# A change to a kernel

A Trainium2 kernel in raw Bass. Each change is traced through the code before it is run; then its result is given, and at the end why.

## The inputs

From the reference program:

~~~python
kernel_name = 'mk_adj_resnorm_d4_adj_r2_21c3e9'
~~~

The reference program's inputs, by name, type and shape:

~~~text
x: float32 [8192, 128]
adj: int32 [8192, 8192]
L0_gnn_a: float32 [256, 1]
L1_gnn_W_fc: float32 [128, 128]
L1_gnn_b_fc: float32 [128]
L1_gnn_w_att: float32 [256]
L1_gnn_b_att: float32 []
L2_gnn_W_w: float32 [128, 128]
L2_gnn_W_b: float32 [128]
L2_gnn_a: float32 [256, 1]
L3_gnn_W: float32 [128, 128]
L3_gnn_a: float32 [256, 1]
~~~

## The kernel

This version passes the check below. Parts that the changes do not touch are left out, as marked.

~~~python
from contextlib import ExitStack
import concourse.bass as bass
from concourse import mybir
P = 128
D = 128
TILES = 4
W = TILES * P
CHUNKS = 8
PB = 2 * CHUNKS
PCOLS = PB * P
RING = 8
QB = 4
QUADS = PB // QB
LAYERS = 4
AHEAD = 1
SLOPE = [0.01, None, 0.2, 0.2]
EPS = 1e-5
KAPPA = 8.0
CAP = 78.0
VC = D + 1
DL = D - 1
ALU = mybir.AluOpType
ACT = mybir.ActivationFunctionType
AX = mybir.AxisListType
# ... lines 25 to 30 left out
RMAX = bass.bass_isa.ReduceOp.max
class Chain:
    def __init__(self, engine, semaphore):
        self.engine, self.semaphore, self.at = engine, semaphore, 0
    def then(self, instruction):
        instruction.then_inc(self.semaphore, 1)
        self.at = self.at + 1
        self.engine.wait_ge(self.semaphore, self.at)
def gat4(nc, x, adj, a0, w1, b1, a1, w2, b2, a2, w3, a3, out):
    N = x.shape[0]
    NB = N // P
    S = NB // TILES
    PARTS = NB // PB
    NC = NB // 2
    TAIL = [6, 6, 6, 9]
    with ExitStack() as ctx:
        def sb(name, shape, dt, stack=ctx):
            return stack.enter_context(nc.sbuf_tensor(name, shape, dt))
        def sem(name):
            return ctx.enter_context(nc.semaphore(name))
        X = sb("X", [P, NB, D], F32)
        w_rows = sb("w_rows", [P, 2, W], F32)
        mask = sb("mask", [P, PARTS, TILES * PCOLS], U8)
        ident = sb("ident", [P, P], F32)
        ones = sb("ones", [P, P], F32)
        zeros = sb("zeros", [P, W], BF16)
        Wl = {1: sb("W1", [P, D], F32), 2: sb("W2", [P, D], F32), 3: sb("W3", [P, D], F32)}
        acol = {l: sb(f"acol{l}", [P, 2], F32) for l in (1, 2, 3)}
        arows = {l: sb(f"arows{l}", [P, 2, D], F32) for l in (1, 2, 3)}
        Wnat = {l: sb(f"Wnat{l}", [P, VC], F32) for l in (1, 2, 3)}
        bias_rows = {1: sb("bias1", [P, D], F32), 2: sb("bias2", [P, D], F32)}
        bcol = sb("bcol", [P, 1], F32)
        bdot = sb("bdot", [P, 2], F32)
        beta = sb("beta", [P, 1], F32)
        scores = sb("scores", [P, NB, 2], F32)
        tcol = sb("tcol", [P, NB], F32)
        wcol = sb("wcol", [P, NB], F32)
        w_diag = sb("w_diag", [P, TILES, P], F32)
        tpart = sb("tpart", [P, 1], F32)
        tmax = sb("tmax", [P, 1], F32)
        sbias = sb("sbias", [P, 1], F32)
        ccol = sb("ccol", [P, NB], F32)
        vcol = sb("vcol", [P, NB], F32)
        xsums = sb("xsums", [P, TILES, D], F32)
        xtot = sb("xtot", [P, 1], F32)
        xrows = sb("xrows", [P, P], F32)
        mean = sb("mean", [P, D], F32)
        flag = sb("flag", [P, TILES], F32)
        den = sb("den", [P, TILES], F32)
        rinv = sb("rinv", [P, TILES], F32)
        G = sb("G", [P, TILES, D], F32)
        Z = sb("Z", [P, TILES, D], F32)
        stats = sb("stats", [P, TILES, 6], F32)
        mv = sb("mv", [P, TILES, 2], F32)
        spread = sb("spread", [P, TILES], F32)
        minus = sb("minus", [P, TILES], F32)
        power = sb("power", [P, TILES], F32)
        rstd = sb("rstd", [P, TILES], F32)
        shift = sb("shift", [P, TILES], F32)
        Xnew = sb("Xnew", [P, TILES, D], F32)
        aggr = sb("aggr", [P, W], F32)
        with ExitStack() as stack:
            pair = sb("pair", [P, RING, 2, W], F32, stack)
            y = sb("y", [P, NB, VC], F32, stack)
            arows[0] = sb("arows0", [P, 2, D], F32, stack)
            avec = sb("avec", [P, 2, P], F32, stack)
            WT = sb("WT", [P, D], F32, stack)
            bcols = sb("bcols", [P, P], F32, stack)
            adj_in = sb("adj_in", [P, TILES, PCOLS], I32, stack)
            bytes_in = sb("bytes_in", [P, TILES, PCOLS], U8, stack)
        with ExitStack() as stack:
            bits_r = sb("bits_r", [P, RING, 2, W], F32R, stack)
            y1_r = sb("y1_r", [P, NB, 2, D], F32R, stack)
            y1_raw = sb("y1_raw", [P, 2, TILES, D], F32, stack)
        full = sb("full", [P, RING, W], F32)
        split = sb("split", [P, RING, W], F32)
# ... lines 107 to 110 left out
        y_split_raw = sb("y_split_raw", [P, 2, 2, D], F32)
        ps = ctx.enter_context(nc.psum_tensor("ps", [P, 8, 512], F32))
        scratch = nc.dram_tensor("mask_scratch", (S, PARTS, P, TILES * PCOLS), U8, kind="Internal").ap()
# ... lines 114 to 121 left out
        fills_made = sem("fills_made")
# ... lines 123 to 133 left out
        piece_kept = sem("piece_kept")
# ... lines 135 to 160 left out
        xrows_made = sem("xrows_made")
        mean_summed = sem("mean_summed")
        mean_kept = sem("mean_kept")
        y_full_made = sem("y_full_made")
        y_raw_made = sem("y_raw_made")
        y_high_made = sem("y_high_made")
        y0_made = sem("y0_made")
        y0_more = sem("y0_more")
        y_made = sem("y_made")
        s_scored = sem("s_scored")
        w_asked = sem("w_asked")
        w_made = sem("w_made")
        diag_made = sem("diag_made")
        w_spread = sem("w_spread")
        w_kept = sem("w_kept")
        vec_step = sem("vec_step")
        dve_waited = sem("dve_waited")
        act_waited = sem("act_waited")
        sp_waited = sem("sp_waited")
        x_v = x.rearrange("(c p b) d -> p c (b d)", p=P, b=QB)
        out_v = out.rearrange("(s p b) d -> s p (b d)", p=P, b=QB)
        adj_v = adj.rearrange("(s p b) (m j) -> s b m p j", p=P, b=QB, m=PARTS)
        words = mask[:, :, :].bitcast(I32)
        halves = mask[:, :, :].rearrange("p m (t w) -> p m t w", t=TILES).bitcast(U16)
        quads = mask[:, :, :].rearrange("p m (t c i b) -> p m t c i b", t=TILES, c=QUADS, b=QB)
        bytes32 = bytes_in[:, :, :].bitcast(F32)
        def sums0(slot):
            return ps[:, bass.ds(2 * slot, 2), :].rearrange("p k (t e) -> p (k t) e", t=2)
        def sumsT(slot):
            return ps[:, bass.ds(slot, 1), :].rearrange("p k i -> p (k i)")
        NAT = ps[:, 2:4, :].rearrange("p k (t e) -> p (k t) e", t=2)
        X_SUM = ps[:, 3, 0:1]
        MEAN_BANK = 0
        HAS_S = (0, 2, 3)
        s_before = {l: sum(S for k in HAS_S if k < l) for l in range(LAYERS)}
        def natural(l, slot):
            return sums0(slot) if l == 0 else NAT
        def w_bank(s):
            return 1 if isinstance(s, int) and s == 0 else 4
        def w_sums(l, s):
            if l == 0:
                return ps[:, w_bank(s), :]
            return ps[:, bass.ds(6 + s % 2, 1), :].rearrange("p a i -> p (a i)")
        def w_count(l, s):
            return s_before[l] + s
        def split_count(l, s, c):
            return ((l - 2) * S + s) * NC + c
        def y_count(l, q):
            return (l - 1) * S + q
        block = ctx.enter_context(nc.Block())
        @block.sync
        def _(sp):
            def load_piece(s, m, t):
                g = s * PARTS + m
                if not (isinstance(g, int) and g == 0):
                    if t == TILES - 1:
                        sp.wait_ge(piece_signed, g)
                    else:
                        sp.wait_ge(piece_compared, (g - 1) * (TILES - 1) + t + 1)
                sp.dma_start(adj_in[:, t, :], adj_v[s, t, m]).then_inc(adj_loaded[t], 16)
# ... lines 221 to 224 left out
            for t in range(TILES):
                load_piece(0, 0, t)
            def superblock0(s, last):
                for m in range(PARTS):
                    for t in range(TILES):
                        if m + 1 < PARTS:
                            load_piece(s, m + 1, t)
                        elif not last:
                            load_piece(s + 1, 0, t)
                    sp.wait_ge(piece_kept, TILES * (s * PARTS + m + 1))
                    sp.sem_inc(sp_waited, 1)
                    sp.dma_start(scratch[s, m].bitcast(I32), words[:, m, :]).then_inc(mask_saved[m], 16)
            with sp.Fori(0, S - 1) as s:
                superblock0(s, False)
            superblock0(S - 1, True)
            def load_part(l, s, m):
                if l == 1 or (l == 2 and isinstance(s, int)):
                    sp.wait_ge(pair_made, ((l * S + s - 1) * PARTS + m + 1) * CHUNKS)
                else:
                    sp.wait_ge(split_made, split_count(l, s - 1, CHUNKS * (m + 1)))
                sp.sem_inc(sp_waited, 1)
                sp.dma_start(words[:, m, :], scratch[s, m].bitcast(I32)).then_inc(mask_loaded[m], 16)
            for l in range(1, LAYERS):
                for m in range(PARTS):
                    sp.wait_ge(mask_saved[m], 16 * S)
                    load_part(l, 0, m)
                with sp.Fori(1, S) as s:
                    for m in range(PARTS):
                        load_part(l, s, m)
        @block.gpsimd
        def _(pool):
            nc.gpsimd.memset(ident[:, :], 0.0).then_inc(ident_zeroed, 1)
            nc.gpsimd.memset(power[:, :], -0.5).then_inc(ident_zeroed, 1)
            pool.wait_ge(ident_zeroed, 2)
            nc.gpsimd.affine_select(out=ident[:, :], in_=ident[:, :], compare_op=ALU.not_equal, fill=1.0, base=0,
                                    pattern=[[-1, P]], channel_multiplier=1).then_inc(ident_made, 1)
            pool.sem_inc(low_made, RING)
            def norm(l, s):
                pool.wait_ge(moments_made, 2 * (l * S + s + 1))
                nc.gpsimd.tensor_tensor(rstd[:, :], spread[:, :], power[:, :], ALU.pow).then_inc(rstd_made, 1)
                pool.wait_ge(rstd_made, l * S + s + 1)
                nc.gpsimd.tensor_tensor(shift[:, :], minus[:, :], rstd[:, :], ALU.mult).then_inc(norm_ready, 1)
            def add_x(l, s, rows):
                n = (l + 1) * S + s
                pool.wait_ge(x_added, n) if not (isinstance(n, int) and n == 0) else None
                nc.gpsimd.tensor_tensor(xsums[:, :, :], xsums[:, :, :], rows, ALU.add).then_inc(x_added, 1)
            def add_new(l, s):
                pool.wait_ge(x_new, l * S + s + 1)
                add_x(l, s, Xnew[:, :, :])
            def zero_sums(l):
                pool.wait_ge(x_summed, l + 1)
                nc.gpsimd.memset(xsums[:, :, :], 0.0).then_inc(xsums_zeroed, 1)
                pool.wait_ge(xsums_zeroed, l + 2)
            def low_weights(l, s, c):
                pool.wait_ge(high_made, split_count(l, s, c + 1))
                nc.gpsimd.tensor_tensor(split_lo[:, c % RING, :], split[:, c % RING, :],
                                        split_hi[:, c % RING, :].bitcast(F32), ALU.subtract).then_inc(low_made, 1)
            def low_values(l, q):
                pool.wait_ge(y_high_made, y_count(l, q + 1))
                if l == 1:
                    b = slice(TILES * q, TILES * (q + 1))
                    nc.gpsimd.tensor_tensor(y1_r[:, b, 1, :], y1_raw[:, q % 2, :, :],
                                            y1_r[:, b, 0, :].bitcast(F32), ALU.subtract).then_inc(y_made, 1)
                else:
                    b = slice(2 * q, 2 * q + 2)
                    nc.gpsimd.tensor_tensor(y_split_r[:, b, 1, :], y_split_raw[:, q % 2, :, :],
                                            y_split_r[:, b, 0, :].bitcast(F32), ALU.subtract).then_inc(y_made, 1)
            def superblock(l, s, first):
                for c in range(NC):
                    low_weights(l, s, c)
                    if first and c % 2 == 1 and c // 2 + AHEAD < S:
                        low_values(l, c // 2 + AHEAD)
                    if c == 2 * CHUNKS - 1 and not first:
                        norm(l, s - 1)
                    if c == 3 * CHUNKS and not first and l < LAYERS - 1:
                        add_new(l, s - 1)
            nc.gpsimd.memset(xsums[:, :, :], 0.0).then_inc(xsums_zeroed, 1)
            pool.wait_ge(xsums_zeroed, 1)
            def add_input(q):
                pool.wait_ge(x_loaded[4 * q // S], 16)
                add_x(-1, q, X[:, TILES * q:TILES * (q + 1), :])
            for q in range(S // 2):
                add_input(q)
            for l in range(LAYERS):
                pool.wait_ge(tpart_made, l + 1)
                nc.gpsimd.partition_all_reduce(tmax[:, :], tpart[:, :], P, RMAX).then_inc(tmax_made, 1)
                if l:
                    for q in range(S if l == 1 else AHEAD):
                        low_values(l, q)
                if l == 0:
                    for q in range(S // 2, S):
                        add_input(q)
                    for m in range(1, PARTS):
                        pool.wait_ge(exps_made, 1)
                        b = slice(PB * m, PB * (m + 1))
                        nc.gpsimd.tensor_tensor(
                            y[:, b, 0:D], X[:, b, :],
                            vcol[:, b].rearrange("p (q a) -> p q a", a=1).broadcast_to([P, PB, D]),
                            ALU.mult).then_inc(y0_more, 1)
                if l < LAYERS - 1:
                    zero_sums(l)
                if l < 2:
                    with pool.Fori(0, S) as s:
                        norm(l, s)
                        add_new(l, s)
                else:
                    superblock(l, 0, True)
                    with pool.Fori(1, S) as s:
                        superblock(l, s, False)
                    norm(l, S - 1)
                    if l < LAYERS - 1:
                        add_new(l, S - 1)
        @block.scalar
        def _(act):
            act.sem_inc(x_kept, 16)
            act.dma_start(arows[0][:, :, :].rearrange("p h k -> p (h k)"),
                          a0.rearrange("(a k) -> a k", a=1).broadcast_to([P, 2 * D])).then_inc(scores_loaded, 16)
            for l, a in ((1, a1), (2, a2), (3, a3)):
                with nc.allow_non_contiguous_dma(reason="256 numbers"):
                    act.dma_start(acol[l][:, :], a.rearrange("(h k) -> k h", h=2)).then_inc(consts_loaded, 16)
            for l, w in ((1, w1), (2, w2), (3, w3)):
                act.dma_start(Wl[l][:, :], w).then_inc(consts_loaded, 16)
            for l, b in ((1, b1), (2, b2)):
                act.dma_start(bias_rows[l][:, :], b.rearrange("(a d) -> a d", a=1).broadcast_to([P, D]))\
# ... lines 349 to 353 left out
            def sign_piece(s, m):
                g = s * PARTS + m
                t = TILES - 1
                act.wait_ge(adj_loaded[t], 16 * (g + 1))
                nc.scalar.activation(adj_in[:, t, :].bitcast(F32), adj_in[:, t, :], ACT.Relu)\
                    .then_inc(piece_positive, 1)
                if not (isinstance(g, int) and g == 0):
                    act.wait_ge(piece_turned, TILES * g)
                act.wait_ge(piece_positive, g + 1)
                nc.scalar.activation(bytes_in[:, t, :], adj_in[:, t, :].bitcast(F32), ACT.Sign)\
                    .then_inc(piece_signed, 1)
            def keep_piece(s, m, t):
                n = (s * PARTS + m) * TILES + t
                act.wait_ge(piece_turned, n + 1)
                if t == 0 and not (isinstance(s, int) and s == 0):
                    act.wait_ge(pair_made, ((s - 1) * PARTS + m + 1) * CHUNKS)
                    act.wait_ge(mask_saved[m], 16 * s)
                nc.scalar.activation(halves[:, m, t, :], ps[:, 4 + t, :].bitcast(U16), ACT.Copy)\
                    .then_inc(piece_kept, 1)
            def high_values(l, q):
                raw = y1_raw if l == 1 else y_split_raw
                if q >= 2:
                    act.wait_ge(y_made, y_count(l, q - 1))
                for t in range(0 if l == 1 else 1, TILES, 1 if l == 1 else 2):
                    k = TILES * q + t
                    to = raw[:, q % 2, t if l == 1 else t // 2, :]
                    nc.scalar.activation(to[:, 0:DL], X[:, k, 0:DL], ACT.Identity, scale=vcol[:, k:k + 1])
                v = vcol[:, TILES * q:TILES * (q + 1)]
                if l > 1:
                    v = v.rearrange("p (c b) -> p c b", b=2)[:, :, 1]
                nc.scalar.activation(raw[:, q % 2, :, DL], v, ACT.Copy).then_inc(y_raw_made, 1)
                act.wait_ge(y_raw_made, y_count(l, q + 1))
                to = y1_r[:, TILES * q:TILES * (q + 1), 0, :] if l == 1 else y_split_r[:, 2 * q:2 * q + 2, 0, :]
                nc.scalar.activation(to, raw[:, q % 2, :, :], ACT.Copy).then_inc(y_high_made, 1)
            def make_diag(l, s):
                n = w_count(l, s)
                if l == 0:
                    w = wcol[:, bass.ds(TILES * s, TILES)]
                    act.wait_ge(w_asked, s + 1)
                    act.sem_inc(act_waited, 1)
                    nc.scalar.activation(w, w, ACT.Exp, scale=1.0 - SLOPE[l]).then_inc(w_made, 1)
                    act.wait_ge(w_made, s + 1)
                if not (isinstance(n, int) and n == 0):
                    act.wait_ge(w_spread, n)
                act.sem_inc(act_waited, 1)
                for t in range(TILES):
                    last = nc.scalar.activation(w_diag[:, t, :], ident[:, :], ACT.Identity,
                                                scale=wcol[:, bass.ds(TILES * s + t, 1)])
                last.then_inc(diag_made, 1)
            def keep_w(l, s):
                act.wait_ge(w_spread, w_count(l, s) + 1)
                if l == 0 and not (isinstance(s, int) and s < 2):
                    act.wait_ge(pair_made, (s - 1) * NC)
                nc.scalar.activation(w_rows[:, bass.ds(s % 2, 1), :].rearrange("p a i -> p (a i)"),
                                     ps[:, w_bank(s), :], ACT.Copy).then_inc(w_kept, 1)
            def between(l):
                if l:
                    act.wait_ge(x_kept, 16 * (l * S + 1))
                act.wait_ge(exponents_made, l + 1)
                if l != 1:
                    nc.scalar.activation(ccol[:, :], ccol[:, :], ACT.Exp)
                    if l:
                        nc.scalar.activation(wcol[:, :], wcol[:, :], ACT.Exp, scale=1.0 - SLOPE[l])
                nc.scalar.activation(vcol[:, :], vcol[:, :], ACT.Exp).then_inc(exps_made, 1)
                act.wait_ge(exps_made, l + 1)
                if l in HAS_S:
                    make_diag(l, 0)
                if l == 0:
                    nc.scalar.activation(y[:, :, D], vcol[:, :], ACT.Copy).then_inc(y0_made, 1)
                if l == 0:
                    keep_w(l, 0)
                if l == 0:
                    sign_piece(0, 0)
                    for t in range(TILES):
                        keep_piece(0, 0, t)
                act.wait_ge(mean_summed, l + 1)
                nc.scalar.activation(mean[:, :], ps[:, MEAN_BANK, 0:D], ACT.Copy).then_inc(mean_kept, 1)
                if l == 0:
                    sign_piece(0, 1)
                    return
                for q in range(S if l == 1 else AHEAD):
                    high_values(l, q)
            def keep_sums(l, s):
                if l == 1:
                    act.wait_ge(pair_free, RING + (S + s + 1) * NC)
                else:
                    act.wait_ge(split_free, RING + split_count(l, s + 1, 0))
                nc.scalar.activation(aggr[:, :], sumsT(s % 2), ACT.Copy).then_inc(aggr_kept, 1)
            def elu(s):
                act.wait_ge(elu_asked, s + 1)
                nc.scalar.activation(G[:, :, :], G[:, :, :], ACT.Exp).then_inc(elu_done, 1)
            def normalise(l, s):
                act.wait_ge(norm_ready, l * S + s + 1)
# ... lines 447 to 450 left out
                for t in range(TILES):
                    last = nc.scalar.activation(Xnew[:, t, :], Z[:, t, :], ACT.Identity,
                                                bias=shift[:, t:t + 1], scale=rstd[:, t:t + 1])
                last.then_inc(x_new, 1)
                act.wait_ge(x_new, l * S + s + 1)
                if l < LAYERS - 1:
                    act.dma_start(X[:, bass.ds(TILES * s, TILES), :], Xnew[:, :, :]).then_inc(x_kept, 16)
                else:
                    act.dma_start(out_v[s], Xnew[:, :, :].rearrange("p b d -> p (b d)"))\
                        .then_inc(x_kept, 16)
            def superblock0(s, first, last):
                for m in range(PARTS):
                    if m + 1 < PARTS or not last:
                        for t in range(TILES):
                            keep_piece(s if m + 1 < PARTS else s + 1, (m + 1) % PARTS, t)
                    if m + 2 < PARTS or not last:
                        sign_piece(s if m + 2 < PARTS else s + 1, (m + 2) % PARTS)
                    if m == 1 and not last:
                        make_diag(0, s + 1)
                    if m == 2 and not last:
                        keep_w(0, s + 1)
                    if m == 1 and not first:
                        normalise(0, s - 1)
            def tail(l, s):
                if l:
                    keep_sums(l, s)
                if l == LAYERS - 1:
                    elu(s)
                normalise(l, s)
            def superblock(l, s, first, last):
                for c in range(NC):
                    act.wait_ge(split_made, split_count(l, s, c + 1))
# ... lines 483 to 516 left out
        def _(pe):
            pe.sem_inc(pair_free, RING)
            def turn_piece(s, m, t):
                g = s * PARTS + m
                if t == TILES - 1:
                    pe.wait_ge(piece_signed, g + 1)
                else:
                    pe.wait_ge(piece_compared, g * (TILES - 1) + t + 1)
                if not (isinstance(g, int) and g == 0):
                    pe.wait_ge(piece_kept, (g - 1) * TILES + t + 1)
                for c in range(QUADS):
                    last = pe.transpose(ps[:, 4 + t, c * P:(c + 1) * P],
                                        bytes32[:, t, c * P:(c + 1) * P], ident[:, :])
                last.then_inc(piece_turned, 1)
            pe.wait_ge(ident_made, 1)
            def make_constants():
                pe.wait_ge(consts_loaded, 16 * 12)
                for l in (1, 2, 3):
                    if l > 1:
                        pe.wait_ge(w_turn_kept, l - 1)
                    pe.transpose(ps[:, 2, 0:P], Wl[l][:, :], ident[:, :]).then_inc(w_turned, 1)
                    pe.wait_ge(w_turn_kept, l)
                    pe.wait_ge(avec_made, 2 * l)
                    if l > 1:
                        pe.wait_ge(arows_kept, l - 1)
                    for h in range(2):
                        pe.matmul(ps[:, 1, h * D:(h + 1) * D], avec[:, h, :], WT[:, :], start=True, stop=True)\
                            .then_inc(arows_summed, 1)
                pe.wait_ge(fills_made, 3)
                pe.matmul(ps[:, 0, 0:2], bcols[:, :], acol[2][:, :], start=True, stop=True).then_inc(bias_scored, 1)
                pe.wait_ge(arows_kept, 3)
            def spread_w(l, s):
                n = w_count(l, s)
                pe.wait_ge(diag_made, n + 1)
                if l == 0 and not (isinstance(n, int) and n == 0):
                    pe.wait_ge(w_kept, n)
                pe.matmul(w_sums(l, s), ones[:, :], w_diag[:, :, :].rearrange("p t i -> p (t i)"),
                          start=True, stop=True).then_inc(w_spread, 1)
            def between(l):
                if l == 0:
                    spread_w(0, 0)
                    for t in range(TILES - 1):
                        turn_piece(0, 0, t)
                    pe.wait_ge(w_kept, 1)
                    make_constants()
                    turn_piece(0, 0, TILES - 1)
                pe.wait_ge(x_added, (l + 1) * S)
                for t in range(TILES):
                    last = pe.matmul(X_SUM, xsums[:, t, :], ones[:, 0:1], start=t == 0, stop=t == TILES - 1)
                last.then_inc(x_summed, 1)
                pe.wait_ge(xrows_made, l + 1)
                of_mean = pe.matmul(ps[:, MEAN_BANK, 0:D], xrows[:, :], Wl[l][:, :] if l else ident[:, :],
                                    start=True, stop=l not in bias_rows)
                if l in bias_rows:
                    of_mean = pe.matmul(ps[:, MEAN_BANK, 0:D], ident[:, :], bias_rows[l][:, :],
                                        start=False, stop=True)
                of_mean.then_inc(mean_summed, 1)
                if l > 1:
                    spread_w(l, 0)
                if l == 0:
                    pe.wait_ge(y0_made, 2)
                pe.wait_ge(mean_kept, l + 1)
            def superblock0(s, slot, first, last):
                if not (isinstance(s, int) and s < 2):
                    pe.wait_ge(scored, S + s - 1)
                for k in range(2):
                    pe.matmul(sums0(slot)[:, 2 * k:2 * k + 2, 0:VC], zeros[:, 0:P], zeros[:, 0:2 * VC],
                              start=True, stop=False, skip_group_check=True)
                for m in range(PARTS):
                    end = m == PARTS - 1
                    if first and m:
                        pe.wait_ge(y0_more, m)
                    for c in range(CHUNKS):
                        pe.wait_ge(pair_made, s * NC + CHUNKS * m + c + 1)
                        for b in range(2):
                            for t in range(TILES):
                                mm = pe.matmul(sums0(slot)[:, t, 0:VC], pair[:, c % RING, b, t * P:(t + 1) * P],
                                               y[:, PB * m + 2 * c + b, :], start=False,
                                               stop=end and c == CHUNKS - 1 and b == 1, skip_group_check=True)
                        mm.then_inc(pair_free, 1)
                        if m == 3 and c == 0 and not last:
                            pe.wait_ge(w_kept, s + 2)
                        if c < TILES and (not end or not last):
                            turn_piece(s if not end else s + 1, (m + 1) % PARTS, c)
                        if m == 2 and c == CHUNKS - 1 and not last:
                            pe.wait_ge(piece_kept, TILES * (s * PARTS + 3) + 1)
                            spread_w(0, s + 1)
            def natural_sums(l, s):
                pe.wait_ge(aggr_kept, (l - 1) * S + s + 1)
                if not (isinstance(s, int) and s == 0 and l == 1):
                    pe.wait_ge(sums_read, l * S + s)
                for t in range(TILES):
                    last = pe.matmul(NAT[:, t, 0:VC], aggr[:, t * P:(t + 1) * P], Wnat[l][:, :],
                                     start=t % 2 == 0, stop=True, skip_group_check=True)
                last.then_inc(rows_summed, 1)
            def superblock(l, s, first, last):
                to = sumsT(s % 2)
                for c in range(NC):
# ... lines 615 to 627 left out
                    else:
                        pe.wait_ge(full_made, split_count(l, s, c + 1))
                        pe.matmul(to, y_full[:, c, :], full[:, c % RING, :], start=opens, stop=False,
                                  skip_group_check=True).then_inc(full_free, 1)
                        if first and c % 2 == 0:
                            pe.wait_ge(y_made, y_count(l, c // 2 + 1))
# ... lines 634 to 638 left out
                        pe.matmul(to, y_split_r[:, c, 0, :], low, start=False, stop=ends,
                                  skip_group_check=True).then_inc(split_free, 1)
                    if l > 1 and c == 6 and not last:
                        spread_w(l, s + 1)
# ... lines 643 to 649 left out
            superblock0(0, 0, True, False)
            with pe.Fori(1, S - 2, 2) as s:
                superblock0(s, 1, False, False)
                superblock0(s + 1, 0, False, False)
            superblock0(S - 1, 1, False, True)
            for l in range(1, LAYERS):
                between(l)
                superblock(l, 0, True, False)
                with pe.Fori(1, S - 1) as s:
                    superblock(l, s, False, False)
                superblock(l, S - 1, False, True)
                natural_sums(l, S - 1)
        @block.vector
        def _(dve):
            chain = Chain(dve, vec_step)
            nc.vector.memset(ones[:, :], 1.0).then_inc(fills_made, 1)
            nc.vector.memset(zeros[:, :], 0.0).then_inc(fills_made, 1)
            def compare_piece(s, m, t):
                g = s * PARTS + m
                dve.wait_ge(adj_loaded[t], 16 * (g + 1))
                if not (isinstance(g, int) and g == 0):
                    dve.wait_ge(piece_turned, (g - 1) * TILES + t + 1)
                nc.vector.tensor_scalar(bytes_in[:, t, :], adj_in[:, t, :], 0.0, None, ALU.is_gt)\
                    .then_inc(piece_compared, 1)
            def score_rows(l, s, t, rows, which=None):
                if t == 0 and not (isinstance(s, int) and s == 0 and l == 0):
                    dve.wait_ge(scored, l * S + s)
                for h in which or ((0, 1) if l in HAS_S else (1,)):
                    last = nc.vector.scalar_tensor_tensor(
                        (G, Z)[h][:, t, :], rows, 1.0, arows[l][:, h, :], ALU.mult, ALU.mult,
                        accum_out=scores[:, bass.ds(TILES * s + t, 1), h])
                if t == TILES - 1:
                    last.then_inc(scored, 1)
            dve.wait_ge(scores_loaded, 16)
            for s in range(S):
# ... lines 685 to 687 left out
            def score_s(s, t):
                n = nc.vector.scalar_tensor_tensor(
                    G[:, t, :], X[:, bass.ds(TILES * s + t, 1), :].rearrange("p a d -> p (a d)"), 1.0,
                    arows[0][:, 0, :], ALU.mult, ALU.mult, accum_out=scores[:, bass.ds(TILES * s + t, 1), 0])
                if t == TILES - 1:
                    n.then_inc(s_scored, 1)
                    dve.wait_ge(s_scored, s + 1)
                    nc.vector.tensor_scalar(wcol[:, bass.ds(TILES * s, TILES)], scores[:, bass.ds(TILES * s, TILES), 0],
                                            tmax[:, 0:1], CAP / (1.0 - SLOPE[0]), ALU.add, ALU.min)\
                        .then_inc(w_asked, 1)
            def make_constants():
                dve.wait_ge(consts_loaded, 16 * 12)
                dve.wait_ge(fills_made, 2)
                nc.vector.tensor_scalar(bcols[:, :], ones[:, :], bcol[:, 0:1], None, ALU.mult).then_inc(fills_made, 1)
                nc.vector.memset(beta[:, :], 0.0).then_inc(fills_made, 1)
                for l in (1, 2, 3):
                    dve.wait_ge(w_turned, l)
                    if l > 1:
                        dve.wait_ge(arows_summed, 2 * (l - 1))
                    nc.vector.tensor_copy(WT[:, :], ps[:, 2, 0:P]).then_inc(w_turn_kept, 1)
                    for h in range(2):
                        nc.vector.tensor_scalar(avec[:, h, :], ones[:, :], acol[l][:, h:h + 1], None, ALU.mult)\
# ... lines 710 to 713 left out
                dve.wait_ge(bias_scored, 1)
                dve.wait_ge(fills_made, 4)
                chain.then(nc.vector.tensor_copy(bdot[:, :], ps[:, 0, 0:2]))
                dve.wait_ge(ident_made, 1)
                for l in (1, 2, 3):
                    chain.then(nc.vector.tensor_tensor(Wnat[l][:, 0:D], Wl[l][:, :], Wnat[l][:, 0:D], ALU.subtract))
                    nc.vector.tensor_copy(Wnat[l][:, D:VC], ident[:, DL:D]).then_inc(wnat_made, 1)
                for l in bias_rows:
                    nc.vector.scalar_tensor_tensor(Wnat[l][:, 0:D], bias_rows[l][:, :], ident[:, DL:D],
                                                   Wnat[l][:, 0:D], ALU.mult, ALU.add).then_inc(wnat_made, 1)
                dve.wait_ge(wnat_made, 5)
                chain.then(nc.vector.tensor_tensor(beta[:, :], bdot[:, 0:1], bdot[:, 1:2], ALU.add))
            def between(l):
                dve.wait_ge(scored, (l + 1) * S)
                nc.vector.tensor_reduce(tpart[:, :], scores[:, :, 1], AX.X, ALU.max).then_inc(tpart_made, 1)
                dve.wait_ge(tmax_made, l + 1)
                chain.then(nc.vector.tensor_scalar(tcol[:, :], scores[:, :, 1], tmax[:, 0:1], None, ALU.subtract))
                if l != 1:
                    chain.then(nc.vector.tensor_scalar(ccol[:, :], tcol[:, :], -(1.0 - SLOPE[l]), CAP,
                                                       ALU.mult, ALU.min))
                    if l == 2:
                        chain.then(nc.vector.tensor_tensor(sbias[:, :], tmax[:, :], beta[:, :], ALU.add))
                    if l:
                        guard = sbias if l == 2 else tmax
                        chain.then(nc.vector.tensor_scalar(wcol[:, :], scores[:, :, 0], guard[:, 0:1],
                                                           CAP / (1.0 - SLOPE[l]), ALU.add, ALU.min))
                nc.vector.tensor_scalar(vcol[:, :], tcol[:, :], KAPPA, None, ALU.subtract)\
                    .then_inc(exponents_made, 1)
                if l == 0:
                    for t in range(TILES):
                        score_s(0, t)
                    dve.wait_ge(exps_made, 1)
                    nc.vector.tensor_tensor(y[:, 0:PB, 0:D], X[:, 0:PB, :],
                                            vcol[:, 0:PB].rearrange("p (q a) -> p q a", a=1).broadcast_to([P, PB, D]),
                                            ALU.mult).then_inc(y0_made, 1)
                    for t in range(TILES - 1):
                        compare_piece(0, 0, t)
                    make_constants()
                dve.wait_ge(x_summed, l + 1)
                chain.then(nc.vector.tensor_copy(xtot[:, :], X_SUM))
                if l:
                    dve.wait_ge(mean_summed, l)
                nc.vector.tensor_scalar(xrows[:, :], ones[:, :], xtot[:, 0:1], 1.0 / N, ALU.mult, ALU.mult)\
                    .then_inc(xrows_made, 1)
                dve.wait_ge(exps_made, l + 1)
                if l > 1:
                    v = vcol[:, :].rearrange("p (c b) -> p c b", b=2)
                    nc.vector.tensor_copy(y_full[:, :, DL], v[:, :, 0])
                    nc.vector.tensor_tensor(y_full[:, :, 0:DL],
                                            X[:, :, :].rearrange("p (c b) d -> p c b d", b=2)[:, :, 0, 0:DL],
                                            v[:, :, 0:1].broadcast_to([P, NC, DL]), ALU.mult)\
                        .then_inc(y_full_made, 1)
            def step(l, s, slot, m, c, ring):
                if l < 2:
                    dve.wait_ge(pair_free, (l * S + s) * NC + CHUNKS * m + c + 1)
                for b in range(2):
# ... lines 770 to 782 left out
                    else:
                        rows = w_rows[:, slot, :] if l == 0 else ps[:, 6 + slot, :]
                        done = nc.vector.scalar_tensor_tensor(
                            weights, rows.rearrange("p (t i) -> p t i", t=TILES),
                            ccol[:, bass.ds(PB * m + c * 2 + b, 1)], bits, ALU.max, ALU.mult)
                    if b or l > 1:
                        done.then_inc(made, 1)
            def tail(l, s, slot, base):
                chain.at = base
                old = X[:, bass.ds(TILES * s, TILES), :]
                got = natural(l, slot)
                if l == 0:
                    dve.wait_ge(pair_free, RING + (s + 1) * NC)
                else:
                    dve.wait_ge(rows_summed, (l - 1) * S + s + 1)
                chain.then(nc.vector.tensor_scalar(flag[:, :], got[:, :, D], 0.0, None, ALU.is_equal))
                chain.then(nc.vector.tensor_tensor(den[:, :], got[:, :, D], flag[:, :], ALU.add))
                chain.then(nc.vector.reciprocal(rinv[:, :], den[:, :]))
                yield
                dve.wait_ge(mean_kept, l + 1)
                dve.wait_ge(scored, (l + 1) * S + (s if l < LAYERS - 1 else 0))
                if l == LAYERS - 1:
                    dve.wait_ge(x_new, l * S + s)
                for t in range(TILES):
                    if l < LAYERS - 1:
                        g = nc.vector.scalar_tensor_tensor(G[:, t, :], mean[:, :], flag[:, t:t + 1],
                                                           X[:, bass.ds(TILES * s + t, 1), :].rearrange("p a d -> p (a d)"),
                                                           ALU.mult, ALU.add)
                    else:
                        g = nc.vector.tensor_scalar(G[:, t, :], mean[:, :], flag[:, t:t + 1], None, ALU.mult)
                chain.then(g)
                yield
                for t in range(TILES):
                    z = nc.vector.scalar_tensor_tensor(Z[:, t, :], got[:, t, 0:D], rinv[:, t:t + 1], G[:, t, :],
                                                       ALU.mult, ALU.add)
                z.then_inc(sums_read, 1)
                dve.wait_ge(sums_read, l * S + s + 1)
                yield
                if l == LAYERS - 1:
                    nc.vector.tensor_scalar(G[:, :, :], Z[:, :, :], 0.0, None, ALU.min).then_inc(elu_asked, 1)
                    chain.then(nc.vector.tensor_scalar(Z[:, :, :], Z[:, :, :], 0.0, None, ALU.max))
                    yield
                    dve.wait_ge(elu_done, s + 1)
# ... lines 826 to 833 left out
                yield
                dve.sem_inc(dve_waited, 1)
                for t in range(TILES):
                    b = nc.vector.bn_aggr(mv[:, t, :], stats[:, t, :])
                chain.then(b)
                nc.vector.tensor_scalar(spread[:, :], mv[:, :, 1], EPS, None, ALU.add).then_inc(moments_made, 1)
                nc.vector.tensor_scalar(minus[:, :], mv[:, :, 0], -1.0, None, ALU.mult).then_inc(moments_made, 1)
            def superblock(l, s, slot, first, last, base):
                for m in range(PARTS):
                    loaded = (piece_kept, TILES * (s * PARTS + m + 1)) if l == 0 else \
                        (mask_loaded[m], 16 * ((l - 1) * S + s + 1))
                    behind = not first and m == 1
                    if l != 1 and m == 0:
                        dve.wait_ge(w_spread if l else w_kept, w_count(l, s) + 1)
                    if behind:
                        stages = tail(l, s - 1, 1 - slot, base + (s - 1) * TAIL[l])
# ... lines 850 to 877 left out
_INS = ["x", "adj", "L0_gnn_a", "L1_gnn_W_fc", "L1_gnn_b_fc", "L1_gnn_w_att", "L2_gnn_W_w", "L2_gnn_W_b",
        "L2_gnn_a", "L3_gnn_W", "L3_gnn_a"]
def kernel(**inputs):
# ... lines 881 to 886 left out
    for name in _INS:
# ... lines 888 to 891 left out
        args.append(nc.dram_tensor(f"in_{name}_dram", a.shape, _mybir.dt.from_np(a.dtype), kind="ExternalInput").ap())
    n, d = inputs["x"].shape
    args.append(nc.dram_tensor("out_0_dram", (n, d), _mybir.dt.float32, kind="ExternalOutput").ap())
# ... lines 895 to 898 left out
~~~

## The check

Each version is built for the chip and then run in the instruction-level simulator with its race detector on. The run must end, and the outputs must be finite and agree with the reference within bounds. A version can fail by a data race, a semaphore race, a deadlock, NaN or inf, wrong values, a read of memory that it has not written, or a refusal by the build. The simulator fills memory that was never written with NaN and refuses most reads of bytes that still belong to an earlier tile. The race detector takes semaphore waits and drains, with what follows from them, as order. Queue order serves between TensorE's matmuls and transposes, except in the row-tile case below; on another engine it does not order a compute instruction's write after an earlier compute instruction's read, whatever the distance. It also counts as data races, when nothing orders them, two engines on one PSUM bank and 32-partition quadrant, reads included; two matmuls from different row tiles of one tiling mode into one bank and quadrant; and two Pool instructions in which different Q7 cores both read or both write the same 16 partitions, the cores being counted from each operand's start partition. A wait on an engine's compute instruction covers its earlier compute instructions. Most reads of SBUF or PSUM bytes last written under another tensor's name are refused, padding included.

## Change 1, to the kernel above

~~~diff
--- before.py
+++ after.py
@@ -65,7 +65,10 @@
         scores = sb("scores", [P, NB, 2], F32)
         tcol = sb("tcol", [P, NB], F32)
         wcol = sb("wcol", [P, NB], F32)
-        w_diag = sb("w_diag", [P, TILES, P], F32)
+        w_diag = sb("w_diag", [P, 2, TILES, P], F32R)
+        w_high = sb("w_high", [P, NB], F32R)
+        w_low = sb("w_low", [P, NB], F32)
+        ones_r = sb("ones_r", [P, P], F32R)
         tpart = sb("tpart", [P, 1], F32)
         tmax = sb("tmax", [P, 1], F32)
         sbias = sb("sbias", [P, 1], F32)
@@ -170,6 +173,9 @@
         s_scored = sem("s_scored")
         w_asked = sem("w_asked")
         w_made = sem("w_made")
+        w_high_made = sem("w_high_made")
+        w_low_made = sem("w_low_made")
+        ones_cast = sem("ones_cast")
         diag_made = sem("diag_made")
         w_spread = sem("w_spread")
         w_kept = sem("w_kept")
@@ -190,7 +196,10 @@
             return ps[:, bass.ds(slot, 1), :].rearrange("p k i -> p (k i)")
         NAT = ps[:, 2:4, :].rearrange("p k (t e) -> p (k t) e", t=2)
         X_SUM = ps[:, 3, 0:1]
-        MEAN_BANK = 0
+        def mean_bank(l):
+            return 4 if l else 0
+        def mean_of(l):
+            return ps[:, mean_bank(l), 0:D] if l else mean[:, :]
         HAS_S = (0, 2, 3)
         s_before = {l: sum(S for k in HAS_S if k < l) for l in range(LAYERS)}
         def natural(l, slot):
@@ -264,6 +273,10 @@
                 nc.gpsimd.tensor_tensor(rstd[:, :], spread[:, :], power[:, :], ALU.pow).then_inc(rstd_made, 1)
                 pool.wait_ge(rstd_made, l * S + s + 1)
                 nc.gpsimd.tensor_tensor(shift[:, :], minus[:, :], rstd[:, :], ALU.mult).then_inc(norm_ready, 1)
+            def low_w(n, columns):
+                pool.wait_ge(w_high_made, n + 1)
+                nc.gpsimd.tensor_tensor(w_low[:, columns], wcol[:, columns], w_high[:, columns].bitcast(F32),
+                                        ALU.subtract).then_inc(w_low_made, 1)
             def add_x(l, s, rows):
                 n = (l + 1) * S + s
                 pool.wait_ge(x_added, n) if not (isinstance(n, int) and n == 0) else None
@@ -308,6 +321,10 @@
             for l in range(LAYERS):
                 pool.wait_ge(tpart_made, l + 1)
                 nc.gpsimd.partition_all_reduce(tmax[:, :], tpart[:, :], P, RMAX).then_inc(tmax_made, 1)
+                if l == 0:
+                    low_w(0, slice(0, TILES))
+                elif l > 1:
+                    low_w(S + l - 2, slice(0, NB))
                 if l:
                     for q in range(S if l == 1 else AHEAD):
                         low_values(l, q)
@@ -323,7 +340,14 @@
                             ALU.mult).then_inc(y0_more, 1)
                 if l < LAYERS - 1:
                     zero_sums(l)
-                if l < 2:
+                if l == 0:
+                    with pool.Fori(0, S - 1) as s:
+                        low_w(s + 1, bass.ds(TILES * (s + 1), TILES))
+                        norm(l, s)
+                        add_new(l, s)
+                    norm(l, S - 1)
+                    add_new(l, S - 1)
+                elif l == 1:
                     with pool.Fori(0, S) as s:
                         norm(l, s)
                         add_new(l, s)
@@ -393,12 +417,18 @@
                     act.sem_inc(act_waited, 1)
                     nc.scalar.activation(w, w, ACT.Exp, scale=1.0 - SLOPE[l]).then_inc(w_made, 1)
                     act.wait_ge(w_made, s + 1)
+                    nc.scalar.activation(w_high[:, bass.ds(TILES * s, TILES)], w, ACT.Copy).then_inc(w_high_made, 1)
                 if not (isinstance(n, int) and n == 0):
                     act.wait_ge(w_spread, n)
                 act.sem_inc(act_waited, 1)
                 for t in range(TILES):
-                    last = nc.scalar.activation(w_diag[:, t, :], ident[:, :], ACT.Identity,
-                                                scale=wcol[:, bass.ds(TILES * s + t, 1)])
+                    nc.scalar.activation(w_diag[:, 0, t, :], ident[:, :], ACT.Identity,
+                                         scale=wcol[:, bass.ds(TILES * s + t, 1)])
+                act.wait_ge(w_low_made, s + 1 if l == 0 else S + l - 1)
+                act.sem_inc(act_waited, 1)
+                for t in range(TILES):
+                    last = nc.scalar.activation(w_diag[:, 1, t, :], ident[:, :], ACT.Identity,
+                                                scale=w_low[:, bass.ds(TILES * s + t, 1)])
                 last.then_inc(diag_made, 1)
             def keep_w(l, s):
                 act.wait_ge(w_spread, w_count(l, s) + 1)
@@ -413,7 +443,10 @@
                 if l != 1:
                     nc.scalar.activation(ccol[:, :], ccol[:, :], ACT.Exp)
                     if l:
-                        nc.scalar.activation(wcol[:, :], wcol[:, :], ACT.Exp, scale=1.0 - SLOPE[l])
+                        nc.scalar.activation(wcol[:, :], wcol[:, :], ACT.Exp, scale=1.0 - SLOPE[l])\
+                            .then_inc(w_made, 1)
+                        act.wait_ge(w_made, S + l - 1)
+                        nc.scalar.activation(w_high[:, :], wcol[:, :], ACT.Copy).then_inc(w_high_made, 1)
                 nc.scalar.activation(vcol[:, :], vcol[:, :], ACT.Exp).then_inc(exps_made, 1)
                 act.wait_ge(exps_made, l + 1)
                 if l in HAS_S:
@@ -426,9 +459,9 @@
                     sign_piece(0, 0)
                     for t in range(TILES):
                         keep_piece(0, 0, t)
-                act.wait_ge(mean_summed, l + 1)
-                nc.scalar.activation(mean[:, :], ps[:, MEAN_BANK, 0:D], ACT.Copy).then_inc(mean_kept, 1)
-                if l == 0:
+                if l == 0:
+                    act.wait_ge(mean_summed, 1)
+                    nc.scalar.activation(mean[:, :], ps[:, mean_bank(0), 0:D], ACT.Copy).then_inc(mean_kept, 1)
                     sign_piece(0, 1)
                     return
                 for q in range(S if l == 1 else AHEAD):
@@ -550,8 +583,13 @@
                 pe.wait_ge(diag_made, n + 1)
                 if l == 0 and not (isinstance(n, int) and n == 0):
                     pe.wait_ge(w_kept, n)
-                pe.matmul(w_sums(l, s), ones[:, :], w_diag[:, :, :].rearrange("p t i -> p (t i)"),
-                          start=True, stop=True).then_inc(w_spread, 1)
+                if isinstance(n, int) and n == 0:
+                    pe.wait_ge(ones_cast, 1)
+                for part in range(2):
+                    last = pe.matmul(w_sums(l, s), ones_r[:, :],
+                                     w_diag[:, part, :, :].rearrange("p t i -> p (t i)"),
+                                     start=part == 0, stop=part == 1)
+                last.then_inc(w_spread, 1)
             def between(l):
                 if l == 0:
                     spread_w(0, 0)
@@ -565,17 +603,19 @@
                     last = pe.matmul(X_SUM, xsums[:, t, :], ones[:, 0:1], start=t == 0, stop=t == TILES - 1)
                 last.then_inc(x_summed, 1)
                 pe.wait_ge(xrows_made, l + 1)
-                of_mean = pe.matmul(ps[:, MEAN_BANK, 0:D], xrows[:, :], Wl[l][:, :] if l else ident[:, :],
+                if l == 1:
+                    pe.wait_ge(piece_kept, TILES * PARTS * S)
+                of_mean = pe.matmul(ps[:, mean_bank(l), 0:D], xrows[:, :], Wl[l][:, :] if l else ident[:, :],
                                     start=True, stop=l not in bias_rows)
                 if l in bias_rows:
-                    of_mean = pe.matmul(ps[:, MEAN_BANK, 0:D], ident[:, :], bias_rows[l][:, :],
+                    of_mean = pe.matmul(ps[:, mean_bank(l), 0:D], ident[:, :], bias_rows[l][:, :],
                                         start=False, stop=True)
                 of_mean.then_inc(mean_summed, 1)
                 if l > 1:
                     spread_w(l, 0)
                 if l == 0:
                     pe.wait_ge(y0_made, 2)
-                pe.wait_ge(mean_kept, l + 1)
+                    pe.wait_ge(mean_kept, 1)
             def superblock0(s, slot, first, last):
                 if not (isinstance(s, int) and s < 2):
                     pe.wait_ge(scored, S + s - 1)
@@ -664,6 +704,8 @@
             chain = Chain(dve, vec_step)
             nc.vector.memset(ones[:, :], 1.0).then_inc(fills_made, 1)
             nc.vector.memset(zeros[:, :], 0.0).then_inc(fills_made, 1)
+            dve.wait_ge(fills_made, 1)
+            nc.vector.tensor_copy(ones_r[:, :], ones[:, :]).then_inc(ones_cast, 1)
             def compare_piece(s, m, t):
                 g = s * PARTS + m
                 dve.wait_ge(adj_loaded[t], 16 * (g + 1))
@@ -799,17 +841,17 @@
                 chain.then(nc.vector.tensor_tensor(den[:, :], got[:, :, D], flag[:, :], ALU.add))
                 chain.then(nc.vector.reciprocal(rinv[:, :], den[:, :]))
                 yield
-                dve.wait_ge(mean_kept, l + 1)
+                dve.wait_ge(mean_summed if l else mean_kept, l + 1)
                 dve.wait_ge(scored, (l + 1) * S + (s if l < LAYERS - 1 else 0))
                 if l == LAYERS - 1:
                     dve.wait_ge(x_new, l * S + s)
                 for t in range(TILES):
                     if l < LAYERS - 1:
-                        g = nc.vector.scalar_tensor_tensor(G[:, t, :], mean[:, :], flag[:, t:t + 1],
+                        g = nc.vector.scalar_tensor_tensor(G[:, t, :], mean_of(l), flag[:, t:t + 1],
                                                            X[:, bass.ds(TILES * s + t, 1), :].rearrange("p a d -> p (a d)"),
                                                            ALU.mult, ALU.add)
                     else:
-                        g = nc.vector.tensor_scalar(G[:, t, :], mean[:, :], flag[:, t:t + 1], None, ALU.mult)
+                        g = nc.vector.tensor_scalar(G[:, t, :], mean_of(l), flag[:, t:t + 1], None, ALU.mult)
                 chain.then(g)
                 yield
                 for t in range(TILES):
~~~

### Trace

1. The diff, hunk by hunk.
 - Buffers: `w_diag` goes from [P,4,128] F32 to [P,2,4,128] F32R; `w_high`, `w_low` [P,NB] and `ones_r` [P,P] are new.
 - Semaphores: `w_high_made`, `w_low_made`, `ones_cast`.
 - `mean_bank(l)` is bank 0 for layer 0 and bank 4 after; `mean_of(l)` reads PSUM for l > 0.
 - Pool: `low_w`, called before the layer-0 loop, inside it, and once for each of layers 2 and 3. The layer-0 loop is cut to `Fori(0, S - 1)` plus a last trip.
 - ACT: `make_diag` writes `w_high`, the high diagonal, waits `w_low_made`, then writes the low diagonal. `between` counts `w_made` for l = 2, 3.
 - ACT: the mean copy stays only for l = 0.
 - PE: `spread_w` is two F32R matmuls into one bank; the mean matmul moves, with a `piece_kept` wait at l = 1.
 - DVE: `ones_r` copy; `tail` waits `mean_summed` for l > 0 and reads bank 4.

2. Sizes. `m == 3` in PE's `superblock0` and `TILES * (s * PARTS + 3) + 1` need PARTS of at least 4; `c % 2 == 1 and c // 2 + AHEAD < S` pairs NC/2 with S. With PARTS = 4: NB = 64, S = 16, NC = 32. PARTS = 8 would double `X` and `mask` to 64 KiB each and could not sit beside the split buffers.

3. Is the SBUF growth harmless? Growth per partition: `w_diag` +2048, `w_high` 256, `w_low` 256, `ones_r` 512, so 3072 bytes. The old permanent buffers, in bytes:
 - `X` 32768, `w_rows` 4096, `mask` 32768: 69632.
 - `ident` 512, `ones` 512, `zeros` 1024, `Wl` 1536: 73216.
 - `acol` 24, `arows` 3072, `Wnat` 1548, `bias_rows` 1024, `bcol`/`bdot`/`beta` 16: 78900.
 - `scores` 512, `tcol` and `wcol` 512, `w_diag` 2048, `tpart`/`tmax`/`sbias` 12, `ccol` and `vcol` 512: 82496.
 - `xsums` 2048, `xtot` 4, `xrows` 512, `mean` 512, `flag`/`den`/`rinv` 48: 85620.
 - `G` and `Z` 4096, `stats` 96, `mv` 32, five [P,4] columns 80, `Xnew` and `aggr` 4096: 94020.

4. The part above them. The two inner stacks are released, so they overlap what follows. The first is 109824 (`pair` 32768, `y` 33024, `adj_in` 32768, `bytes_in` 8192, small ones 3072); the second 102400.
 The third group is `full` 16384, `split` 16384, `y_split_raw` 2048, and lines 107 to 110, which are left out. Printed uses give their extents: `split_hi[:, c % RING, :].bitcast(F32)` is 16384; `split_lo[:, c % RING, :]` beside it is 16384 if four bytes wide; `y_full[:, c, :]` over NC rows, a partner of F32 `full`, is 16384; `y_split_r[:, b, 0, :].bitcast(F32)` over [NC,2,D] is 32768. The group is then 116736.

5. Totals: before, 94020 + 116736 = 210756. The Trainium skill (SBUF page) gives 224 KiB active less 16 KiB of DMA-descriptor scratch, about 208 KiB, or 212992 bytes. The old kernel has 2236 bytes to spare, which agrees with its passing. After the change the sum is 213828, which is 836 too many. Two things here are not printed: the dtype of `split_lo`, and whether the left-out construction of the kernel keeps the usual scratch. Nothing in the diff frees a buffer; `mean` stays allocated.

6. New operands. `ones_r` is cast on DVE after `fills_made` reaches 1, and PE waits `ones_cast` 1 at n = 0. ACT writes F32R elsewhere (`y1_r` in `high_values`), and Pool `subtract` reads an F32R buffer through `.bitcast(F32)` as `low_values` does. Pool touches only SBUF. The accumulating pair starts with `part == 0` and stops with `part == 1`. Rounding: the high diagonal is wcol times 1 rounded to F32R, `w_high` is wcol rounded the same way, and `w_low` is the rest.

7. Semaphore values. `w_made`: 16 in layer 0, then 17 and 18; the waits `S + l - 1` give 17 and 18. `w_high_made`: `low_w(S + l - 2)` waits 17 and 18. `w_low_made`: layer 0 waits s+1, later 17 and 18. The counts agree.

8. Do the new waits close a circle in layer 0? Pool's trip s is `low_w(s + 1, ...)`, `norm(l, s)`, `add_new(l, s)`, and `add_new` has `pool.wait_ge(x_new, l * S + s + 1)`. ACT's `superblock0(s)` at m = 1 runs `make_diag(0, s + 1)` and only then `normalise(0, s - 1)`.
 - s = 0: `make_diag(0, 1)` waits `w_low_made` 2; Pool has done `low_w(0)` and reaches `low_w(1)` in trip 0. It passes; `first` skips `normalise`.
 - s = 1: `make_diag(0, 2)` raises `w_high_made` to 3, writes the high diagonal, and waits `w_low_made` 3. That is `low_w(2)`, first line of Pool's trip 1. Pool is still in trip 0, at `add_new(0, 0)`, waiting `x_new` 1. The increment `last.then_inc(x_new, 1)` belongs to `normalise(0, 0)`, which ACT issues after `make_diag(0, 2)`.
 ACT waits for Pool and Pool waits for ACT. The old `make_diag` waited for nothing from Pool there. Part of `normalise` is left out, but its `x_new` increment is printed. A kernel that builds stops here on every schedule.

9. Mean in bank 4. At l = 1 PE waits `piece_kept` for 4·4·16 = 256, ACT's last read of banks 4 to 7 in layer 0. For layers 2 and 3 bank 4 holds only the mean: `w_sums` uses banks 6 and 7 and `natural` banks 2 and 3. Before overwriting bank 4 at l, PE waits `xrows_made` l+1, issued by DVE after the previous layer's tails, so the old mean has been read. `scalar_tensor_tensor` in `tail` takes one PSUM tensor, `mean_of(l)`; the other, X, is in SBUF.

10. Reuse of `w_high`, `w_low`, `wcol`. ACT rewrites `w_high` at l = 2 after it waited `w_low_made` 16. Pool rewrites `w_low` after `w_high_made` 17, issued behind ACT's diagonals. DVE rewrites `wcol` after `tmax_made`, which follows Pool's `low_w`. These are ordered.

11. Weighing. Two faults stand. The buffers come to 213828 bytes against about 208 KiB, met while the kernel is built and before any instruction runs; it rests on one unprinted dtype and the usual scratch. The circle of step 8 is certain for any build that gets through, and is met later. The forecast is a refusal by the build for lack of SBUF, with the hang as the next likeliest result.

Verdict before the run: the build refuses it (chance of passing: 2 in 100).

### Result

The version was refused by the build.

~~~text
AssertionError: ran out of SBUF while allocating tensor y_split_raw (dt.float32[128, 2, 2, 128]); need 2048B, have 576B (base=228768, top=229344)
  line 937, in kernel: gat4(nc, *args)
  line 114, in gat4: y_split_raw = sb("y_split_raw", [P, 2, 2, D], F32)
  line 48, in sb: return stack.enter_context(nc.sbuf_tensor(name, shape, dt))
~~~

## Trying a fix

The message says that `y_split_raw` needs 2048 bytes while only 576 remain (229344 - 228768), a shortage of 1472; change 1 adds 3072 bytes, of which 2048 come from `w_diag`. This is the space fault of steps 3 to 5. A repair has to free 1472 bytes; `w_rows`, 4096 bytes, serves layer 0 only and can join the first released stack. The circle of step 8 would show next, so the patch puts `normalise` ahead of `make_diag`.

~~~diff
--- before.py
+++ after.py
@@ -50,5 +50,4 @@
             return ctx.enter_context(nc.semaphore(name))
         X = sb("X", [P, NB, D], F32)
-        w_rows = sb("w_rows", [P, 2, W], F32)
         mask = sb("mask", [P, PARTS, TILES * PCOLS], U8)
         ident = sb("ident", [P, P], F32)
@@ -102,4 +101,5 @@
             adj_in = sb("adj_in", [P, TILES, PCOLS], I32, stack)
             bytes_in = sb("bytes_in", [P, TILES, PCOLS], U8, stack)
+            w_rows = sb("w_rows", [P, 2, W], F32, stack)
         with ExitStack() as stack:
             bits_r = sb("bits_r", [P, RING, 2, W], F32R, stack)
@@ -499,10 +499,10 @@
                     if m + 2 < PARTS or not last:
                         sign_piece(s if m + 2 < PARTS else s + 1, (m + 2) % PARTS)
+                    if m == 1 and not first:
+                        normalise(0, s - 1)
                     if m == 1 and not last:
                         make_diag(0, s + 1)
                     if m == 2 and not last:
                         keep_w(0, s + 1)
-                    if m == 1 and not first:
-                        normalise(0, s - 1)
             def tail(l, s):
                 if l:
~~~

The base before `y_split_raw` falls to 224672, so its end is 226720, below 229344; the first stack grows to 113920 bytes, under the last group's 116736. With `x_new` raised first, Pool leaves its trip and reaches the next `low_w`. The risks are a left-out later use of `w_rows`, a left-out order around `normalise`, and waits lost with the old mean copy. The printed waits cover all three, so a pass is likelier than not. Chance of passing: 77 in 100.

The patched version passed the check.

The run confirms that the version builds and passes; it was not run on a chip. The patch cures the space fault. The swap was not tested alone, so that cure rests on the trace. It gives up issuing `make_diag(0, s + 1)` ahead of `normalise(0, s - 1)`; calling `low_w` a trip earlier on Pool may be another place to mend. "The printed waits cover all three" is false: no printed wait can cover a left-out use of `w_rows` or left-out lines around `normalise`. That `w_rows` serves layer 0 only was read from the printed uses alone.

## Why change 1 failed

An allocation must fit below the top that the allocator reports. That rule comes from the message; the SBUF page's 224 KiB is 229376, 32 more than that top. Without the change's growth there were 1600 bytes to spare, which protected the unchanged `y_split_raw` line in the passing kernel.

The second fault has its own rule, from the code: two engines must not each wait for an increment that the other issues only behind its own wait. The kernel before the change was protected because `make_diag` waited for nothing from Pool.

On a chip. The build refuses this version, so no program exists and nothing reaches a chip.

The trace in hindsight. Steps 3 to 5 decided the result. Step 5 is false in two numbers: "2236 bytes to spare" was 1600 (3072 less 1472), and "836 too many" was 1472. The raw sums recompute, but the allocator's real use was larger; rounding of small tensors likely explains most of that. The extents in step 4 for the left-out lines were inferred, and no message confirms or contradicts each one. The refusal settles step 5's doubts about `split_lo` and scratch only as far as the total: it overflowed.

Step 8's circle recomputes from the printed lines, though no run showed it. The patched version lacks it, since `normalise(0, s - 1)` there comes before `make_diag(0, s + 1)`, and it passed. Part of `normalise` is left out, but its `x_new` increment is printed.

To carry over. When a change adds permanent SBUF buffers to a kernel near the limit, add up the permanent set plus the largest group that shares the released space, and leave margin for the allocator's rounding; a raw byte total can be hundreds of bytes too low.
